# A change to a kernel

A Trainium2 kernel in raw Bass. Each change is traced through the code before it is run; then its result is given, and at the end why.

## The kernel

This version passes the check below. Parts that the changes do not touch are left out, as marked.

~~~python
import concourse.bass as bass
from concourse import mybir
from contextlib import ExitStack
F32 = mybir.dt.float32
I32 = mybir.dt.int32
BF16 = mybir.dt.bfloat16
F16 = mybir.dt.float16
ALU = mybir.AluOpType
ACT = mybir.ActivationFunctionType
AXX = mybir.AxisListType.X
ds = bass.ds
SP = mybir.EngineType.SP
DVE = mybir.EngineType.DVE
POOL = mybir.EngineType.Pool
def build(nc, x, src, dst, W1, b1, W2, b2, ln1_g, ln1_b, ln2_g, ln2_b, ei_w1, ei_b1, ei_w2, ei_b2,
          eu_w1, eu_b1, eu_w2, eu_b2, lne_g, lne_b, ew_w, ew_b, L1_W, L1_b, out):
    P = 128
    N, D = x.shape
    E = src.shape[0]
    NT = -(-N // P)
    NPAD = NT * P
    FULL = N // NT
    REST = N - FULL * NT
    SUB = 4
    GE = SUB * P
    U = 4
    G = -(-E // (GE * U)) * U
    STEPS = G // U
    EPAD = G * GE
    GP = STEPS
    WIN = 32
    MAXR = N // WIN + 1
    NALL = NPAD + WIN
    SW = 32
    SMAXR = N // SW + 1
    HP = P // 2
    HT = NPAD // HP
    CW = 11
    CGE = 2 * P
    CG = 26
    CB = -(-E // (CGE * CG))
    CMAXR = N // CW + 1
    CT = 25
# ... lines 44 to 50 stand in the diff
    PR = ED + D
    K = G * SUB
    CREDIT = 4
    LN_EPS = 1e-5
    def done(i):
        return i + 1 + CREDIT
    ctx = ExitStack()
    with ctx:
        sb = lambda n, s, d=F32: ctx.enter_context(nc.sbuf_tensor(n, s, d))
        sem = lambda n: ctx.enter_context(nc.semaphore(n))
        dram = lambda n, s, d=F32: nc.dram_tensor(n, s, d, kind="Internal").ap()
        rel_d = dram("rel_d", (EPAD,))
        span_d = dram("span_d", (G,), I32)
        base_d = dram("base_d", (G,), I32)
        deg_d = dram("deg_d", (2, NPAD))
        srcp_d = dram("srcp_d", (EPAD,), BF16)
        kept_d = dram("kept_d", (G, P, SUB * D))
        cbase_d = dram("cbase_d", (QG,), I32)
        cspan_d = dram("cspan_d", (QG,), I32)
        cell_d = dram("cell_d", (P, K))
        x_d = dram("x_d", (NPAD, D))
        tab_p = dram("tab_p", (NPAD, ED + D))
        tab_q = dram("tab_q", (NALL, ED))
        tab_pr = dram("tab_pr", (NPAD, PR + D))
        tab_qs = dram("tab_qs", (NALL, PR))
        counts_sb = sb("counts", [P, NT * CN])
        x_sb = counts_sb[:, 0:NT * D].rearrange("p (t d) -> p t d", d=D)
        h_sb = sb("h_sb", [P, NT, D])
        area = counts_sb[:, NT * D:2 * NT * D]
        counts = counts_sb[:, :].bitcast(BF16).rearrange("p (b t n) -> p b t n", b=2, t=NT)
        big = area[:, :].rearrange("p (t d) -> p t d", d=D)
        rows_first = counts_sb[:, 0:2 * U * SUB * (ED + D)].rearrange("p (s u j f) -> p s u j f", s=2, u=U, j=SUB)
        rows_again = counts_sb[:, 0:2 * U * SUB * (PR + D)].rearrange("p (s u j f) -> p s u j f", s=2, u=U, j=SUB)
        assert 2 * U * SUB * (ED + D) <= NT * D and 2 * U * SUB * (PR + D) <= 2 * NT * D and WE <= P
        rows_kept = area[:, 0:2 * U * SUB * D].rearrange("p (s u e) -> p s u e", s=2, u=U)
        o1 = 2 * U * SUB * D
        hotp = area[:, o1:o1 + 2 * GE].bitcast(BF16).rearrange("p (s e) -> p s e", s=4)
        o2 = o1 + 2 * GE
        srcp_row = area[:, o2:o2 + 2 * GE].bitcast(BF16).rearrange("p (s e) -> p s e", s=4)
        assert o2 + 2 * GE <= NT * D
        spare = 2 * NT * D
        sw_ids = counts_sb[:, spare:spare + U * SUB * SW // 2].bitcast(F16).rearrange("p (w c) -> p w c", w=SW)
        spare += U * SUB * SW // 2
        dinv_h3 = counts_sb[:, spare:spare + 3 * HT // 2].bitcast(BF16).rearrange("p (k t) -> p k t", k=3)
        spare += 3 * HT // 2
        dinv_h = counts_sb[:, spare:spare + HT]
        rest_h = counts_sb[:, spare + HT:spare + 3 * HT].rearrange("p (k t) -> p k t", k=2)
        spare += 3 * HT
        fold = counts_sb[:, spare:spare + SW]
        spare += SW
        assert spare <= NT * CN and 3 * HT % 2 == 0
        pieces = sb("pieces", [P, 3 * NT * D // 2 + 2 * 2 * (P + CELLS + 1) // 2])
        h3 = pieces[:, 0:3 * NT * D // 2].bitcast(BF16).rearrange("p (k t d) -> p k t d", k=3, d=D)
        o4 = 3 * NT * D // 2
        hit_p = pieces[:, o4:o4 + 2 * P].bitcast(BF16).rearrange("p (s j n) -> p s j n", s=2, j=2)
        o4 += 2 * P
        hit_c = pieces[:, o4:o4 + 2 * (CELLS + 1)].bitcast(BF16).rearrange("p (s j n) -> p s j n", s=2, j=2)
        dist = pieces[:, 0:GE]
        o6 = GE
        win_hit = pieces[:, o6:o6 + U * SUB * SW // 2].bitcast(BF16).rearrange("p (w c) -> p w c", w=SW)
        o6 += U * SUB * SW // 2
        rel_h = pieces[:, o6:o6 + K // 2].bitcast(F16)
        o6 += K // 2
        hotw = pieces[:, o6:o6 + 2 * U * SUB * SW].rearrange("p (s w c) -> p s w c", s=2, w=SW)
        o6 += 2 * U * SUB * SW
        parts = pieces[:, o6:o6 + 2 * U * D].rearrange("p (s f) -> p s f", s=2)
        o6 += 2 * U * D
        folded = pieces[:, o6:o6 + 2 * U * SW].rearrange("p (s w) -> p s w", s=2)
        o6 += 2 * U * SW
        junk = pieces[:, o6:o6 + U * SUB * HT].rearrange("p (j t) -> p j t", j=U * SUB)
        o6 += U * SUB * HT
        o5 = 0
        rel_rows = pieces[:, o5:o5 + 2 * U * GE].rearrange("p (s u e) -> p s u e", s=2, u=U)
        o5 += 2 * U * GE
        rel_row = rel_rows[ED:WE, :, :, :]
        srct = sb("srct", [P, K])
        iota_t = sb("iota_t", [P, HT])
        neg_p = sb("neg_p", [P, 1])
        s_off = sb("s_off", [P, 1])
        wd = sb("wd", [P, U * SUB])
        wr = sb("wr", [P, U * SUB])
        acc = sb("acc", [P, NALL])
        rel = sb("rel", [P, K])
# ... lines 134 to 140 stand in the diff
        hot = pieces[:, o9:o9 + U * SUB * WIN].rearrange("p (w c) -> p w c", w=WIN)
        o9 += U * SUB * WIN
        win = tmpb[:, 0:2 * U * PR].rearrange("p (s u f) -> p s u f", s=2, u=U)
        wu = sb("wu", [ED, D])
        wts = sb("wts", [P, U, SUB, 2])
        st16 = sb("st16", [P, U * SUB, 6])
        zw16 = sb("zw16", [P, U * SUB])
        zl16 = sb("zl16", [P, U * SUB])
        v16 = sb("v16", [P, U * SUB])
        t16 = sb("t16", [P, U * SUB])
        stage = sb("stage", [P, 2, P])
        tT = pieces[:, o5:o5 + U * GE].rearrange("p (u e) -> p u e", u=U)
        o5 += U * GE
        te = pieces[:, o9:o9 + 2 * SUB * ED].rearrange("p (s j f) -> p s j f", s=2, j=SUB)
        o9 += 2 * SUB * ED
        uT = pieces[:, o5:o5 + 2 * GE].rearrange("p (s e) -> p s e", s=2)
        o5 += 2 * GE
        assert o5 <= o_idx and o6 <= o_idx and o9 <= 3 * NT * D // 2 + 2 * P + 2 * (CELLS + 1) and 2 * U * PR <= K
        base_sb = sb("base_sb", [1, QG], I32)
        cell_ids = sb("cell_ids", [P, CELLS + 1], F16)
        part_ids = sb("part_ids", [P, P], BF16)
        staged_sums = sb("staged_sums", [P, 2, CN])
        iota_row0 = sb("iota_row0", [P, WIN])
        iota_row = sb("iota_row", [P, WIN])
        iota_i = sb("iota_i", [P, WIN], I32)
        iota_c = sb("iota_c", [P, 1], I32)
        iota_col0 = sb("iota_col0", [P, 1])
        iota_col = sb("iota_col", [P, 1])
        ident = sb("ident", [P, P])
        neg_top = sb("neg_top", [1, 1])
        rounds_sb = sb("rounds_sb", [1, 6], I32)
        s1 = sb("s1", [P, NT])
        s2 = sb("s2", [P, NT])
        dinv = sb("dinv", [P, NT])
        cinv = sb("cinv", [P, NT])
        w_pq = sb("w_pq", [P, 2 * ED])
        w1 = sb("w1", [P, D])
        w2 = sb("w2", [P, D])
        u12 = sb("u12", [P, 2 * D])
        u3 = sb("u3", [ED, D])
        l1a = sb("l1a", [P, D])
        l1b = sb("l1b", [P, D])
        rowv = sb("rowv", [P, 7, D])
        eub1 = sb("eub1", [P, 1])
        wz = sb("wz", [P, ED + 1])
        wv = sb("wv", [P, ED + 1])
        wl4 = sb("wl4", [P, SUB, ED])
        wwb = sb("wwb", [ED, P])
        pq_bias = sb("pq_bias", [P, 2 * ED])
        eiw = sb("eiw", [ED, ED])
        eib2 = sb("eib2", [ED, 2])
        eub2 = sb("eub2", [ED, 1])
        ewT = sb("ewT", [ED, P])
        ezT = sb("ezT", [ED, P])
        euwT = sb("euwT", [ED, P])
        lvec = sb("lvec", [ED, 4])
        ewb = sb("ewb", [P, 1])
        ewl = sb("ewl", [P, 1])
        zb = sb("zb", [P, 1])
        hsgw = sb("hsgw", [P, 1])
        ones = sb("ones", [ED, P])
        prod = sb("prod", [ED, 2])
        eps_ln = sb("eps_ln", [P, 1])
        pb = lambda n: ctx.enter_context(nc.psum_tensor(n, [P, 512], F32))
        pt = [pb("pt0"), pb("pt1")]
        pu = [pb("pu0"), pb("pu1")]
        pz = [pb("pz0"), pb("pz1")]
        pd = [pb("pd0"), pb("pd1")]
        s_load = sem("loaded")
        s_store = sem("stored")
        s_pool = sem("pool_step")
        s_dve = sem("dve_step")
        s_act = sem("act_step")
        s_pe = sem("pe_step")
        s_idx = sem("idx_copied")
        s_gat = [[sem(f"rows_in{s}_{u}") for u in range(U)] for s in range(2)]
        s_win = [[sem(f"window_in{s}_{u}") for u in range(U)] for s in range(2)]
        s_hotT = sem("hotT_ready")
        s_hot = sem("hot_ready")
        s_t = sem("t_done")
# ... lines 221 to 281 left out
        all_sems = [s_load, s_store, s_pool, s_dve, s_act, s_pe, s_idx, *sum(s_gat, []), *sum(s_win, []), s_hotT, s_hot, s_t,
# ... lines 283 to 288 left out
        assert sorted(s.num for s in all_sems) == list(range(all_sems[0].num, all_sems[0].num + len(all_sems)))
# ... lines 290 to 311 left out
        cells_i = pieces[:, 0:CELLS + 1].bitcast(I32)
        parts_i = pieces[:, CELLS + 1:CELLS + 1 + P].bitcast(I32)
        o7 = CELLS + 1 + P
        iota_ti = pieces[:, o7:o7 + HT].bitcast(I32)
        sw_i = pieces[:, o7 + HT:o7 + HT + U * SUB * SW].bitcast(I32)
        assert o7 + HT + U * SUB * SW <= 2 * GE + GROW
        ROUND = 1.5 * 2.0 ** 23
        gdst_i = acc[0:GP, 0:GROW].bitcast(I32)
        grel_q = acc[0:GP, 0:GROW]
        gdst = acc[0:GP, GROW:2 * GROW]
        gsrc_i = acc[0:GP, 2 * GROW:3 * GROW].bitcast(I32)
# ... lines 323 to 333 left out
        assert o8 <= o_idx
        gsrcp = tmpb[0:GP, 0:GROW // 2].bitcast(BF16)
        cell_cols = rawz
        span_row = ew[0:1, 0:G].bitcast(I32)
# ... lines 338 to 340 left out
        gint = s2[0:GP, 0:2 * U].bitcast(I32)
        cint = s2[0:GP, 8:8 + 2 * QS].bitcast(I32)
# ... lines 343 to 358 left out
        with nc.Block() as block:
            @block.gpsimd
            def _(pool):
# ... lines 362 to 370 left out
                nc.gpsimd.iota(iota_ti, pattern=[[1, HT]], base=0, channel_multiplier=0).then_inc(s_pool, 1)
# ... lines 372 to 375 left out
                nc.gpsimd.iota(sw_i, pattern=[[1, SW], [0, U * SUB]], base=0, channel_multiplier=0).then_inc(s_pool, 1)
# ... lines 377 to 420 left out
            def _(act):
# ... lines 422 to 462 left out
                for f in range(0, 4 * NF):
                    dest = (idx_all, srct, rel, cell_cols)[f // NF]
# ... lines 465 to 529 left out
            def _(dve):
# ... lines 531 to 541 left out
                nc.vector.tensor_reduce(fold, ident[:, :].rearrange("p (j w) -> p w j", w=SW), axis=AXX, op=ALU.add)
# ... lines 543 to 548 left out
                rel_link(nc.vector.tensor_reduce(gmin, v, axis=AXX, op=ALU.min))
                rel_link(nc.vector.tensor_reduce(gmax, v, axis=AXX, op=ALU.max))
# ... lines 551 to 592 left out
                src_link(nc.vector.tensor_scalar(gq, gsrc, 1.0 / HT, None, ALU.mult))
# ... lines 594 to 602 left out
                src_link(nc.vector.scalar_tensor_tensor(gt, gq, -float(HT), gsrc, ALU.mult, ALU.add))
# ... lines 604 to 606 left out
                src_link(nc.vector.scalar_tensor_tensor(gt, gneg, float(HT), gt, ALU.mult, ALU.add))
                biased(5)
                src_link(nc.vector.tensor_tensor(gsrcp, gq, gneg, ALU.subtract))
                relq_link = chain(dve, s_relq)
                relc = gdst.rearrange("p (q e) -> p q e", e=CGE)
                biased(6)
                relq_link(nc.vector.tensor_reduce(cmin, relc, axis=AXX, op=ALU.min))
                biased(7)
                relq_link(nc.vector.tensor_reduce(cmax, relc, axis=AXX, op=ALU.max))
                biased(8)
                for q in range(QS):
                    relq_link(nc.vector.tensor_scalar(grel_q[:, q * CGE:(q + 1) * CGE], relc[:, q, :], cmin[:, q:q + 1],
                                                      None, ALU.subtract))
                biased(9)
                relq_link(nc.vector.tensor_tensor(cmax, cmax, cmin, ALU.subtract))
                relq_link(nc.vector.tensor_tensor(cbase.rearrange("p (u h) -> p u h", u=U),
                                                  cmin.rearrange("p (u h) -> p u h", u=U),
                                                  gmin.unsqueeze(2).broadcast_to([GP, U, QS // U]), ALU.add))
                relq_link(nc.vector.tensor_copy(cint[:, 0:QS], cbase))
                relq_link(nc.vector.tensor_copy(cint[:, QS:2 * QS], cmax))
                biased(10)
                biased(11)
                biased(12)
                nc.vector.tensor_tensor(eib2[:, 1:2], eib2[:, 0:1], eub2[:, :], ALU.add).then_inc(s_dve, 1)
                nc.vector.tensor_tensor(lvec[:, 3:4], lvec[:, 0:1], lvec[:, 2:3], ALU.mult).then_inc(s_dve, 1)
                dve.wait_ge(s_dve, 2)
                nc.vector.tensor_copy(prod[:, 0:1], lvec[:, 3:4])
                nc.vector.tensor_scalar(wwb[:, :], ones[:, :], lvec[:, 2:3], None, ALU.mult)
                nc.vector.tensor_scalar(ewT[:, ED:P], ones[:, 0:P - ED], eib2[:, 0:1], None, ALU.mult)
                nc.vector.tensor_scalar(ezT[:, ED:P], ones[:, 0:P - ED], eib2[:, 1:2], None, ALU.mult)
                nc.vector.tensor_tensor(prod[:, 1:2], lvec[:, 1:2], lvec[:, 2:3], ALU.mult)
                dve.wait_ge(s_t, 1)
                nc.vector.tensor_copy(ewT[:, 0:ED], pd[0][0:ED, 0:ED])
                nc.vector.tensor_copy(ezT[:, 0:ED], pd[0][0:ED, 0:ED])
                nc.vector.tensor_copy(euwT[:, :], pd[0][0:ED, 256:256 + P]).then_inc(s_dve, 1)
                dve.wait_ge(s_t, 2)
                nc.vector.tensor_copy(wu[:, :], pd[1][0:ED, 0:D])
                for j in range(SUB):
                    nc.vector.tensor_copy(wl4[:, j, :], pd[1][:, 256:256 + ED])
                nc.vector.tensor_tensor(zb[:, :], ewb[:, :], pd[1][:, 141:142], ALU.add)
                nc.vector.tensor_tensor(ewl[:, :], ewb[:, :], pd[1][:, 128:129], ALU.add)
                nc.vector.tensor_copy(wz[:, :], pd[1][:, 160:160 + ED + 1])
                nc.vector.tensor_copy(wv[:, ED:ED + 1], pd[1][:, 136:137])
                nc.vector.tensor_scalar(hsgw[:, :], pd[1][:, 140:141], 0.5, None, ALU.mult)
                nc.vector.tensor_tensor(eub1[:, :], eub1[:, :], pd[1][:, 144:145], ALU.add)
                dve.wait_ge(s_load, 32)
                link = chain(dve, s_pe)
                link(nc.vector.tensor_reduce(rounds_sb[:, 0:1], span_row, axis=AXX, op=ALU.max))
                link(nc.vector.tensor_scalar(rounds_sb[:, 1:2], rounds_sb[:, 0:1], 5, None, ALU.arith_shift_right))
                link(nc.vector.tensor_scalar(rounds_sb[:, 2:3], rounds_sb[:, 1:2], 1, None, ALU.add))
                link(nc.vector.tensor_reduce(rounds_sb[:, 4:5], base_sb[:, :], axis=AXX, op=ALU.max))
                top = neg_top[0:1, 0:1]
                link(nc.vector.tensor_copy(top, rounds_sb[:, 4:5]))
                link(nc.vector.tensor_scalar(top, top, -float(CW // 2), 1.0 / CW, ALU.add, ALU.mult))
                link(nc.vector.tensor_scalar(top, top, ROUND, ROUND, ALU.add, ALU.subtract))
                link(nc.vector.tensor_scalar(top, top, 1.0, None, ALU.add))
                link(nc.vector.tensor_copy(rounds_sb[:, 3:4], top))
        end_stage()
        rounds = nc.values_load(rounds_sb[0:1, 2:3], min_val=1, max_val=MAXR)
        count_rounds = nc.values_load(rounds_sb[0:1, 3:4], min_val=1, max_val=CMAXR)
        def reset_windows(clear_weights=False, clear_rows=0):
            with nc.Block() as block:
                @block.sync
                def _(sp):
                    sp.dma_start(base_sb[:, 0:G], base_d.rearrange("(o g) -> o g", o=1)).then_inc(s_load, 16)
                    sp.wait_ge(s_load, 16)
                @block.vector
                def _(dve):
                    nc.vector.tensor_copy(iota_row[:, :], iota_row0[:, :])
                    nc.vector.tensor_copy(iota_col[:, :], iota_col0[:, :])
                    nc.vector.memset(s_off[:, :], 0.0)
                    if clear_weights:
                        nc.vector.memset(ew[:, :], 0.0)
                    if clear_rows:
                        nc.vector.memset(acc[0:clear_rows, 0:NPAD], 0.0)
            end_stage()
        def next_windows(dve, link):
            link(nc.vector.tensor_scalar(iota_row[:, :], iota_row[:, :], float(WIN), None, ALU.add))
            link(nc.vector.tensor_scalar(iota_col[:, :], iota_col[:, :], float(WIN), None, ALU.add))
            link(nc.vector.tensor_scalar(base_sb[:, 0:G], base_sb[:, 0:G], WIN, NPAD, ALU.add, ALU.min))
        def keep_rows(sp, rows, it, par, k, u, keep):
            sp.wait_ge(s_gat[par][u], 16 * SUB * (k + 1))
# ... lines 689 to 702 stand in the diff
                        pool.nop(nofuse=True)
                        pool.wait_ge(s_keep[par][u], 16 * k)
                        pool.nop(nofuse=True)
# ... lines 706 to 719 stand in the diff
        def edge_round(update):
            width = PR if update else ED
            rows = rows_again if update else rows_first
            gtab, wtab = (tab_pr, tab_qs) if update else (tab_p, tab_q)
            used = s_u if update else s_t
            LINKS = 8
            with nc.Block() as block:
                @block.sync
                def _(sp):
                    def windows_of(it, par, k, u, firsts):
                        i = it * U + u
                        sp.dma_start(rel_row[:, par, u, :],
                                     rel_d[ds(i * GE, GE)].rearrange("(o e) -> o e", o=1)
                                     .broadcast_to([WIN, GE])).then_inc(s_win[par][u], 16)
                        sp.dma_start(win[ED:WE, par, u, 0:width], wtab[ds(firsts[u], WIN), :]
                                     ).then_inc(s_win[par][u], 16)
                    def first_windows(it, par):
                        firsts = bases_of(SP, it)
                        for u in range(U):
                            windows_of(it, par, 0, u, firsts)
                    def step(it, par, k):
                        firsts = bases_of(SP, it + 1)
                        for u in range(U):
                            keep_rows(sp, rows, it - 1, 1 - par, k - 1 + par, u, width)
                            sp.wait_ge(used, done((it - 1) * U + u))
                            windows_of(it + 1, 1 - par, k + par, u, firsts)
                    first_windows(0, 0)
                    first_windows(1, 1)
                    if not update:
                        rows_of = lambda d_: d_.rearrange("(p t) f -> p t f", t=NT)
                        sp.dma_start(rows_of(tab_pr)[:, :, 0:ED], big[:, :, 0:ED]).then_inc(s_store, 16)
                        sp.dma_start(rows_of(tab_qs[0:NPAD, :])[:, :, 0:ED], big[:, :, ED:2 * ED]).then_inc(s_store, 16)
                    with sp.Fori(0, (STEPS - 3) // 2) as q:
                        step(2 * q + 1, 1, q)
                        step(2 * q + 2, 0, q + 1)
                    step(STEPS - 2, 1, STEPS // 2 - 1)
                    for u in range(U):
                        keep_rows(sp, rows, STEPS - 2, 1, STEPS // 2 - 1, u, width)
                    for u in range(U):
                        keep_rows(sp, rows, STEPS - 1, 0, STEPS // 2, u, width)
                    if not update:
                        sp.wait_ge(s_store, 32)
                    for u in range(U):
                        sp.wait_ge(s_keep[0][u], 16 * (STEPS // 2 + 1))
                        sp.wait_ge(s_keep[1][u], 16 * (STEPS // 2))
                @block.gpsimd
                def _(pool):
                    gather_rows(pool, rows, gtab, width + D, used)
                @block.vector
                def _(dve):
                    def hotT_of(it, par, k, u):
                        i = it * U + u
                        dve.wait_ge(s_win[par][u], 32 * (k + 1))
                        dve.wait_ge(s_z, done(i - U))
                        nc.vector.tensor_scalar(
                            tT[ED:WE, u, :], rel_row[:, par, u, :],
                            iota_col[ED:WE, 0:1], None, ALU.is_equal).then_inc(s_hotT, 1)
                    def take_z(it, par, u):
                        i = it * U + u
                        if update:
                            dve.wait_ge(s_z, done(i))
                            z = pz[u % 2][:, 0:SUB * (ED + 1)].rearrange("p (j f) -> p j f", f=ED + 1)
                            for j in range(SUB):
                                nc.vector.bn_stats(st16[:, u * SUB + j, :], z[:, j, 0:ED])
                            nc.vector.tensor_copy(zw16[:, u * SUB:(u + 1) * SUB], z[:, :, ED]).then_inc(s_zcp, 1)
                        else:
                            dve.wait_ge(s_z, done(i))
                            dve.wait_ge(s_zcp, done(i - 2))
                            q = pz[u % 2][:, 0:SUB * ED].rearrange("p (j f) -> p j f", f=ED)
                            nc.vector.tensor_tensor(te[:, u % 2, :, :], rows[:, par, u, :, 0:ED], q, ALU.add
                                                    ).then_inc(s_t, 1)
                            dve.wait_ge(s_t, done(i))
                            nc.vector.scalar_tensor_tensor(te[:, u % 2, :, :].rearrange("p j f -> p (j f)"),
                                                           te[:, u % 2, :, :].rearrange("p j f -> p (j f)"), 0.0,
                                                           wl4[:, :, :].rearrange("p j f -> p (j f)"),
                                                           ALU.max, ALU.mult).then_inc(s_relu, 1)
                            dve.wait_ge(s_relu, done(i))
                            dve.wait_ge(s_sig, done(it - 1))
                            nc.vector.tensor_reduce(zl16[:, u * SUB:(u + 1) * SUB], te[:, u % 2, :, :],
                                                    axis=AXX, op=ALU.add).then_inc(s_zcp, 1)
# ... lines 800 to 819 left out
                    def hot_of(it):
                        dve.wait_ge(s_sum, done(it * U - 1))
                        nc.vector.tensor_tensor(
                            hot[:, :, :], iota_row[:, :].unsqueeze(2).broadcast_to([P, WIN, U * SUB]),
                            rel[:, ds(it * U * SUB, U * SUB)].unsqueeze(1).broadcast_to([P, WIN, U * SUB]),
                            ALU.is_equal).then_inc(s_hot, 1)
                    def keep_weights(it):
                        dve.wait_ge(s_sig, done(it))
                        nc.vector.tensor_copy(rawz[:, ds(it * U * SUB, U * SUB)],
                                              wts[:, :, :, 0].rearrange("p u j -> p (u j)")).then_inc(s_kept, 1)
                    def add(it, u, first):
                        i = it * U + u
                        a = acc[0:2, ds(first, WIN)]
# ... lines 833 to 836 left out
                    def step(it, par, k, behind, last):
                        if behind > 1:
                            keep_weights(it - 2)
                            firsts = bases_of(DVE, it - 2)
                        for u in range(U):
                            if update and not (last and u >= U - 2):
                                if u + 2 < U:
                                    hotT_of(it, par, k, u + 2)
                                else:
                                    hotT_of(it + 1, 1 - par, k + par, u + 2 - U)
                            take_z(it, par, u)
                            if behind > 1:
                                add(it - 2, u, firsts[u])
                            if behind > 0 and u == 0:
                                hot_of(it - 1)
                            if behind > 0 and update and u == 1:
                                scale(it - 1)
                        if update:
                            variance(it)
# ... lines 856 to 865 left out
                    with dve.Fori(0, (STEPS - 3) // 2) as q:
                        step(2 * q + 2, 0, q + 1, 2, False)
                        step(2 * q + 3, 1, q + 1, 2, False)
                    step(STEPS - 1, 0, STEPS // 2, 2, True)
                    if update:
                        scale(STEPS - 1)
                    for it in (STEPS - 2, STEPS - 1):
                        keep_weights(it)
                        firsts = bases_of(DVE, it)
                        for u in range(U):
                            add(it, u, firsts[u])
                            if it < STEPS - 1 and u == 0:
                                hot_of(it + 1)
                @block.tensor
                def _(pe):
                    def t_of(it, par, k, u):
                        i = it * U + u
                        pe.wait_ge(s_relu, done(i - 2))
                        pe.wait_ge(s_gat[par][u], 16 * SUB * (k + 1))
                        pe.nop(nofuse=True)
# ... lines 886 to 890 left out
                        pe.nop(nofuse=True)
# ... lines 892 to 928 left out
                    def q_of(it, par, k, u):
# ... lines 930 to 932 left out
                        pe.wait_ge(s_gat[par][u], 16 * SUB * (k + 1))
                        pe.nop(nofuse=True)
# ... lines 935 to 938 left out
                    def step(it, par, k, first, last):
                        for u in range(U):
                            if not update:
                                q_of(it, par, k, u)
                            elif u < U - 1:
                                t_of(it, par, k, u + 1)
                                z_of(it, u)
                                u_of(it, par, u + 1)
                            elif not last:
                                t_of(it + 1, 1 - par, k + par, 0)
                                z_of(it, u)
                                u_of(it + 1, 1 - par, 0)
                            else:
                                z_of(it, u)
                        if not first:
                            for u in range(U):
                                degree_of(it - 1, u)
# ... lines 956 to 961 left out
                    with pe.Fori(0, (STEPS - 3) // 2) as q:
                        step(2 * q + 1, 1, q, False, False)
                        step(2 * q + 2, 0, q + 1, False, False)
                    step(STEPS - 2, 1, STEPS // 2 - 1, False, False)
                    step(STEPS - 1, 0, STEPS // 2, False, True)
                    for u in range(U):
                        degree_of(STEPS - 1, u)
                @block.scalar
                def _(act):
# ... lines 971 to 1005 left out
                    def step(it, par, k, first, last=False):
                        for u in range(U):
                            if not update and u + 2 < U:
                                hotT_by_distance(it, par, k, u + 2)
                            elif not update and not last:
                                hotT_by_distance(it + 1, 1 - par, k + par, u + 2 - U)
                            if update:
                                relus(it, u)
                            if update and u == 0 and not first:
                                root_of(it - 1)
                            if u == 2 and not first:
                                weights_of(it - 1)
# ... lines 1018 to 1022 left out
                    with act.Fori(0, (STEPS - 3) // 2) as q:
                        step(2 * q + 1, 1, q, False)
                        step(2 * q + 2, 0, q + 1, False)
                    step(STEPS - 2, 1, STEPS // 2 - 1, False)
                    step(STEPS - 1, 0, STEPS // 2, False, True)
                    if update:
                        root_of(STEPS - 1)
                    weights_of(STEPS - 1)
# ... lines 1031 to 1042 left out
        def sum_kept_round(x_again=False):
# ... lines 1044 to 1052 left out
            def two_by_two(eng, step):
                step(0, 0, 0, 0, STEPS)
                with eng.Fori(0, (STEPS - 3) // 2) as q:
                    step(2 * q + 1, 1, q, 1, STEPS)
                    step(2 * q + 2, 0, q + 1, 1, STEPS)
                step(STEPS - 2, 1, (STEPS - 3) // 2, 1, 2)
                step(STEPS - 1, 0, (STEPS - 1) // 2, 1, 1)
            with nc.Block() as block:
                @block.sync
                def _(sp):
                    def load(it, par):
                        for q in range(PAIRS):
                            sp.wait_ge(s_sq, done(it * PAIRS + q - 2 * PAIRS))
                            for h in range(2):
                                sp.dma_start(srcp_row[h * HP:(h + 1) * HP, par * PAIRS + q, :],
                                             srcp_d[ds((it * U + 2 * q + h) * GE, GE)].rearrange("(o e) -> o e", o=1)
                                             .broadcast_to([HP, GE])).then_inc(s_win[par][q], 16)
                        for u in range(U):
                            i = it * U + u
                            sp.wait_ge(s_sum, sums_to(i - 2 * U))
                            sp.dma_start(rows_kept[:, par, u, :], kept_d[ds(i, 1), :, :].rearrange("o p f -> (o p) f")
                                         ).then_inc(s_gat[par][u], 16)
                    def step(it, par, k, before, left):
                        if left > 1:
                            load(it + 1, 1 - par)
# ... lines 1078 to 1085 left out
                def _(act):
# ... lines 1087 to 1105 left out
                    def stage_folded(it, par):
                        act.wait_ge(s_fold, done(it))
                        act.wait_ge(s_acc, done((it - 2) * U + U - 1 + U))
                        nc.scalar.activation(folded[:, par, :], fold_bank[par][:, 0:U * SW], ACT.Copy).then_inc(s_staged, 1)
                    def step(it, par, k, before, left):
                        if before:
                            stage_parts(it - 1, 1 - par)
                        if left > 2:
                            one_hots(it + 2, par, k + 1)
                        if before:
                            stage_folded(it - 1, 1 - par)
# ... lines 1117 to 1119 left out
                    stage_parts(STEPS - 1, 0)
                    stage_folded(STEPS - 1, 0)
                @block.tensor
                def _(pe):
# ... lines 1124 to 1126 left out
                    def look(it, par):
                        for q in range(PAIRS):
# ... lines 1129 to 1132 left out
                            for j in range(SUB):
                                for k in range(3):
                                    for h in range(2):
                                        mm = nc.tensor.matmul(looked[2 * q + h][:, j * HT:(j + 1) * HT],
# ... lines 1137 to 1141 left out
                    def sums(it, par, k):
                        pe.wait_ge(s_hot, done(it))
                        pe.wait_ge(s_stage, done(it - 2))
                        for u in range(U):
                            pe.wait_ge(s_gat[par][u], 16 * (k + 1))
                            for j in range(SUB):
                                nc.tensor.matmul(parts_bank[par][j * SW:(j + 1) * SW, u * D:(u + 1) * D],
# ... lines 1149 to 1151 left out
                    def fold_windows(it, par):
                        pe.wait_ge(s_stage, done(it))
                        pe.wait_ge(s_staged, done(it - 2))
                        for u in range(U):
                            mm = nc.tensor.matmul(fold_bank[par][:, u * SW:(u + 1) * SW], parts[:, par, u * D:(u + 1) * D],
                                                  fold, start=True, stop=True)
                        mm.then_inc(s_fold, 1)
                    def step(it, par, k, before, left):
                        if left > 1:
                            look(it + 1, 1 - par)
                        sums(it, par, k)
                        if before:
                            fold_windows(it - 1, 1 - par)
                    look(0, 0)
                    two_by_two(pe, step)
                    fold_windows(STEPS - 1, 0)
                @block.vector
                def _(dve):
# ... lines 1170 to 1172 left out
                    link(nc.vector.tensor_scalar(rel_h, rel[:, :], s_off[:, 0:1], 2.0 * SW, ALU.subtract, ALU.min))
                    def window_hits(it):
                        dve.wait_ge(s_hot, done(it - 1))
                        nc.vector.tensor_tensor(win_hit, sw_ids,
                                                rel_h[:, ds(it * NS, NS)].unsqueeze(1).broadcast_to([P, SW, NS]),
                                                ALU.is_equal).then_inc(s_hit, 1)
                    def pick(it, u):
# ... lines 1180 to 1182 left out
                        for j in range(SUB):
                            last = nc.vector.scalar_tensor_tensor(
                                junk[:, u * SUB + j, :], iota_t[:, :], srct[:, ds(i * SUB + j, 1)],
                                looked[u][:, j * HT:(j + 1) * HT], ALU.is_equal, ALU.mult,
                                accum_out=wd[:, u * SUB + j:u * SUB + j + 1])
                        last.then_inc(s_pick, 1)
                    def weigh(it):
                        dve.wait_ge(s_pick, done(it * U + U - 1))
                        nc.vector.tensor_tensor(wr[:, :], wd[:, :], ew[:, ds(it * NS, NS)], ALU.mult).then_inc(s_w, 1)
                    def hot_of(it, par):
# ... lines 1193 to 1195 left out
                        nc.vector.tensor_tensor(hotw[:, par, :, :], win_hit,
                                                wr[:, :].unsqueeze(1).broadcast_to([P, SW, NS]),
                                                ALU.mult).then_inc(s_hot, 1)
                    def step(it, par, k, before, left):
                        window_hits(it)
                        for u in range(U):
                            pick(it, u)
                        weigh(it)
                        hot_of(it, par)
                    two_by_two(dve, step)
                @block.gpsimd
                def _(pool):
# ... lines 1208 to 1210 left out
                    def step(it, par, k, before, left):
                        pool.wait_ge(s_staged, done(it))
                        firsts = bases_of(POOL, it)
                        for u in range(U):
                            i = it * U + u
                            a = acc[:, ds(firsts[u], SW)]
                            pool.wait_ge(s_acc, done(i - 1 + U))
                            nc.gpsimd.tensor_tensor(a, a, folded[:, par, u * SW:(u + 1) * SW],
                                                    ALU.add).then_inc(s_acc, 1)
                    two_by_two(pool, step)
            end_stage()
            with nc.Block() as block:
                @block.vector
                def _(dve):
                    nc.vector.tensor_scalar(s_off[:, :], s_off[:, :], float(SW), None, ALU.add)
                    nc.vector.tensor_scalar(base_sb[:, 0:G], base_sb[:, 0:G], SW, NPAD, ALU.add, ALU.min)
            end_stage()
        def count_round():
# ... lines 1229 to 1231 left out
            with nc.Block() as block:
                @block.vector
                def _(dve):
# ... lines 1235 to 1241 left out
                    with dve.Fori(0, CB) as b:
                        for g in range(CG):
                            i = b * CG + g
                            dve.wait_ge(s_built, done(i - 2))
                            for j in range(2):
                                nc.vector.tensor_scalar(hit_p[:, g % 2, j, :], part_ids[:, :],
                                                        ew[:, ds(i * 2 + j, 1)], None, ALU.is_equal)
                                last = nc.vector.tensor_scalar(hit_c[:, g % 2, j, :], cell_ids[:, :],
                                                               code[:, ds(i * 2 + j, 1)], None, ALU.is_equal)
                            last.then_inc(s_hit, 1)
                @block.tensor
                def _(pe):
# ... lines 1254 to 1281 left out
                    with pe.Fori(1, CB // 2) as q:
# ... lines 1283 to 1287 left out
                def _(act):
# ... lines 1289 to 1310 left out
                    with act.Fori(1, CB // 2) as q:
# ... lines 1312 to 1316 left out
                def _(pool):
                    pool.sem_inc(s_acc, CREDIT + CG)
                    def batch(b, par):
                        pool.wait_ge(s_staged, done(b))
                        for g0 in range(0, CG, U):
                            n = min(U, CG - g0)
                            firsts = nc.values_load_multi_w_load_instructions(
                                base_sb[0:1, ds(b * CG + g0, n)], engines=(POOL,), min_val=0, max_val=NPAD)[1]
                            for g in range(g0, g0 + n):
                                a = acc[:, ds(firsts[g - g0], CW)]
# ... lines 1327 to 1329 left out
                    with pool.Fori(0, CB // 2) as q:
# ... lines 1331 to 1540 left out
        def finish_second():
            staged_, turned_, rest_, lanes, (mean_, gap_, var_, rstd_, shift_, *_) = room(area)
            code = tmpb
            with nc.Block() as block:
# ... lines 1545 to 1594 left out
                def _(dve):
# ... lines 1596 to 1616 left out
                    nc.vector.tensor_tensor(ew[:, :], idx_all, srct[:, :], ALU.subtract).then_inc(s_upper, 1)
# ... lines 1618 to 1717 left out
        def finish_last():
            staged_ = room(pieces)[0]
            norms, scales_ = s1, s2
            with nc.Block() as block:
# ... lines 1722 to 1730 left out
                def _(dve):
# ... lines 1732 to 1739 left out
                    def sum_squares(c):
                        a, n = CHUNKS[c]
                        dve.wait_ge(s_sq, c + 1)
                        nc.vector.tensor_reduce(norms[:, a:a + n], h_sb[:, a:a + n, :], axis=AXX, op=ALU.add).then_inc(s_stats, 1)
# ... lines 1744 to 1801 left out
        def transpose_project(source, weight=None, width=D, into=None, add=False, to_acc=False):
# ... lines 1803 to 1806 left out
            assert FULLS % 2 == 0 and FULLS > 2 and width <= P
            def slots(row, n):
                return row[:, 0:n * P].rearrange("p (t f) -> p t f", f=P)
            with nc.Block() as block:
                @block.tensor
                def _(pe):
# ... lines 1813 to 1832 left out
                    with pe.Fori(0, FULLS // 2 - 1) as q:
# ... lines 1834 to 1845 left out
                def _(dve):
                    dve.sem_inc(s_dve, CREDIT)
                    def one(b, par, n):
                        dve.wait_ge(s_pe, done(b))
                        if to_acc:
                            nc.vector.tensor_copy(
                                acc[:, 0:NPAD].rearrange("f (p t) -> f t p", t=NT)[:, ds(b * TB, n), :],
# ... lines 1853 to 1856 left out
                    with dve.Fori(0, FULLS // 2) as q:
# ... lines 1858 to 1862 left out
                def _(act):
# ... lines 1864 to 1866 left out
                    def fetch(b, par, n):
                        act.wait_ge(s_pe, done(b - 2))
                        act.nop(nofuse=True)
                        nc.scalar.activation(slots(staged[:, par, :], n), source[:, ds(b * TB, n), :],
                                             ACT.Copy).then_inc(s_stage, 1)
                    def take(b, par, n):
                        if not to_acc:
                            act.wait_ge(s_u, done(b))
                            act.nop(nofuse=True)
                            nc.scalar.activation(into[:, ds(b * TB, n), 0:width],
# ... lines 1877 to 1879 left out
                    with act.Fori(0, FULLS // 2 - 1) as q:
# ... lines 1881 to 1891 left out
        def degrees():
            with nc.Block() as block:
                @block.sync
                def _(sp):
# ... lines 1896 to 1899 left out
                    for h in range(2):
                        sp.dma_start(dinv_h[h * HP:(h + 1) * HP, :],
                                     deg_d[0, :].rearrange("(p t) -> p t", t=HT)).then_inc(s_load, 16)
# ... lines 1903 to 1924 left out
        def aggregate(x_again=False):
# ... lines 1926 to 1928 left out
            with nc.Fori(0, rounds):
                sum_kept_round(x_again)
        reset_windows(clear_weights=True, clear_rows=2)
        with nc.Fori(0, rounds):
# ... lines 1933 to 1936 left out
        with nc.Fori(0, rounds):
# ... lines 1938 to 1940 left out
        with nc.Fori(0, count_rounds):
# ... lines 1942 to 1962 left out
~~~

## The check

Each version is built for the chip and then run in the instruction-level simulator with its race detector on. The run must end, and the outputs must be finite and agree with the reference within bounds. A version can fail by a data race, a semaphore race, a deadlock, NaN or inf, wrong values, a read of memory that it has not written, or a refusal by the build. The simulator fills memory that was never written with NaN and refuses most reads of bytes that still belong to an earlier tile. The race detector takes semaphore waits and drains, with what follows from them, as order. Queue order serves between TensorE's matmuls and transposes, except in the row-tile case below; on another engine it does not order a compute instruction's write after an earlier compute instruction's read, whatever the distance. It also counts as data races, when nothing orders them, two engines on one PSUM bank and 32-partition quadrant, reads included; two matmuls from different row tiles of one tiling mode into one bank and quadrant; and two Pool instructions in which different Q7 cores both read or both write the same 16 partitions, the cores being counted from each operand's start partition. A wait on an engine's compute instruction covers its earlier compute instructions. Most reads of SBUF or PSUM bytes last written under another tensor's name are refused, padding included.

## Change 1, to the kernel above

~~~diff
--- before.py
+++ after.py
@@ -44,7 +44,7 @@
     CELLS = NT * CW
     CN = CG * CW
     QG = G * GE // CGE
-    assert SUB * SW == P and STEPS % 2 == 1 and SUB * HT <= 512
+    assert SUB * SW == P and STEPS % 4 == 1 and SUB * HT <= 512
     assert CB * CG <= QG and CB % 2 == 1 and CG % 2 == 0 and CGE <= 256
     ED = ei_w2.shape[0]
     WE = ED + WIN
@@ -134,7 +134,7 @@
         ew = sb("ew", [P, K])
         rawz = sb("rawz", [P, K])
         tmpb = sb("tmpb", [P, K])
-        idx = sb("idx", [P, 2, U * SUB], I32)
+        idx = sb("idx", [P, 4, U * SUB], I32)
         o_idx = 3 * NT * D // 2 - K
         idx_all = pieces[:, o_idx:o_idx + K].bitcast(I32)
         o9 = 3 * NT * D // 2
@@ -689,14 +689,17 @@
             sp.dma_start(kept_d[ds(it * U + u, 1), :, :].rearrange("o p (j d) -> (o p) j d", d=D),
                          rows[:, par, u, :, keep:keep + D]).then_inc(s_keep[par][u], 16)
         def gather_rows(pool, rows, table, width, free):
-            def step(it, par, k, first):
+            def indices_of_two(it, k, half, first, n=2):
                 if not first:
-                    for u in range(U):
-                        pool.wait_ge(s_gat[par][u], 16 * SUB * k)
+                    for s in range(2):
+                        for u in range(U):
+                            pool.wait_ge(s_gat[s][u], 16 * SUB * (k - 1))
                     pool.nop(nofuse=True)
-                nc.gpsimd.tensor_copy(idx[:, par, :], idx_all[:, ds(it * U * SUB, U * SUB)]).then_inc(s_idx, 1)
-                pool.wait_ge(s_idx, it + 1)
+                nc.gpsimd.tensor_copy(idx[:, 2 * half:2 * half + n, :].rearrange("p s c -> p (s c)"),
+                                      idx_all[:, ds(it * U * SUB, n * U * SUB)]).then_inc(s_idx, 1)
+                pool.wait_ge(s_idx, k + 1)
                 pool.nop(nofuse=True)
+            def step(it, par, k, half, first):
                 for u in range(U):
                     if not first:
                         pool.wait_ge(free, done((it - 2) * U + u))
@@ -706,14 +709,21 @@
                     for j in range(SUB):
                         pool.indirect_dma_start(
                             out=rows[:, par, u, j, 0:width], out_offset=None, in_=table,
-                            in_offset=bass.IndirectOffsetOnAxis(ap=idx[:, par, u * SUB + j:u * SUB + j + 1], axis=0)
+                            in_offset=bass.IndirectOffsetOnAxis(ap=idx[:, 2 * half + par, u * SUB + j:u * SUB + j + 1], axis=0)
                         ).then_inc(s_gat[par][u], 16)
-            step(0, 0, 0, True)
-            step(1, 1, 0, True)
-            with pool.Fori(0, (STEPS - 3) // 2) as q:
-                step(2 * q + 2, 0, q + 1, False)
-                step(2 * q + 3, 1, q + 1, False)
-            step(STEPS - 1, 0, STEPS // 2, False)
+            def two(it, k, half, first):
+                indices_of_two(it, k, half, first)
+                step(it, 0, k, half, first)
+                step(it + 1, 1, k, half, first)
+            two(0, 0, 0, True)
+            indices_of_two(2, 1, 1, True)
+            step(2, 0, 1, 1, False)
+            step(3, 1, 1, 1, False)
+            with pool.Fori(0, (STEPS - 5) // 4) as q:
+                two(4 * q + 4, 2 * q + 2, 0, False)
+                two(4 * q + 6, 2 * q + 3, 1, False)
+            indices_of_two(STEPS - 1, STEPS // 2, 0, False, 1)
+            step(STEPS - 1, 0, STEPS // 2, 0, False)
         def bases_of(eng, it):
             return nc.values_load_multi_w_load_instructions(
                 base_sb[0:1, ds(it * U, U)], engines=(eng,), min_val=0, max_val=NALL - WIN)[1]
~~~

### Trace

**1. The hunks in order.**
- Hunk 1 changes the assert `STEPS % 2 == 1` to `STEPS % 4 == 1`.
- Hunk 2 grows `idx` from `[P, 2, U*SUB]` to `[P, 4, U*SUB]` int32, so from 128 to 256 bytes per partition.
- Hunk 3 moves the index copy out of `step` into `indices_of_two`. One Pool copy now fills two 16-column slots. The `s_gat` wait covers both parities at `16*SUB*(k-1)`, and the `s_idx` wait becomes `k + 1`.
- Hunk 4 makes the gathers read `idx[:, 2*half + par, ...]` and rearranges the trips: one pair, one hand-written pair, a loop over two pairs, then a single tail step.

**2. The assert.** STEPS is `-(-E // 2048)`, and E is not printed. The other asserts narrow it. QG is 8·STEPS and CB is ceil(E/6656), with `CB * CG <= QG` and CB odd. CB = 5 then needs STEPS = 17, CB = 15 needs 49, CB = 21 needs 69, CB = 31 needs 101 and CB = 37 needs 121, and all of these are 1 mod 4. CB = 7, 13, 23 and 39 give 23, 43, 75 and 127, which are 3 mod 4. `2 * U * PR <= K` asks for K = 16·STEPS of at least 8·PR, which removes small values. The input shape decides the rest. Nothing printed makes the assert fail, and several admissible values satisfy it. This remains a residual risk.

**3. Coverage of the trips.** STEPS = 101 is taken as an example. `two(0, 0, 0, True)` issues steps 0 and 1, and the hand-written pair issues 2 and 3. The loop has (101-5)//4 = 24 trips. Trip q = 0 issues 4, 5, 6 and 7, trip 12 issues 52 to 55, and trip 23 issues 96 to 99. The tail issues 100 with k = 50. Every step occurs once, in order, with k = it//2 and par = it%2, as `keep_rows`, `t_of` and `q_of` expect. The half is k%2: k = 2q+2 uses 0, k = 2q+3 uses 1, and tail k = 50 is even and uses 0. The mod-4 assert makes STEPS//2 even. Coverage is complete.

**4. Indices written and read.** The copy writes `idx[:, 2*half:2*half+n, :]`, flattened to n·16 columns, from `idx_all[:, ds(it*16, n*16)]`. Slot 2·half receives step `it` and slot 2·half+1 receives `it+1`. Step `it` has par 0 and reads slot 2·half; step `it+1` has par 1 and reads the next slot. For pair k = 3, half 1, columns 96..127 go to slots 2 and 3, used by steps 6 and 7. The tail reads columns 1600..1615 of K = 1616 into slot 0 only, and par 0 reads slot 0. With n = 2 the largest start is 98·16 = 1568, ending at 1600. No access leaves either tensor, and no slot is read before its write.

**5. The copy's completion.** Each copy carries `.then_inc(s_idx, 1)`, now one per pair. Pair 0 waits for 1, pair 1 for 2, pair k for k+1 and the tail for 51. That wait matches exactly the increments made so far, because the next copy is issued only after it. Leaving `it + 1` would have hung at pair 1; the new count does not. The gathers sit behind this wait and a `nop`, so the index bytes are in SBUF before they are used. No other printed line waits on `s_idx`.

**6. Can a copy overwrite indices still being read?** Pair k writes the half last read by pair k-2. Each step adds 4·16 = 64 to `s_gat[par][u]`. Completion of pairs 0..k-2 is therefore 64·(k-1) on each of the eight semaphores, and `pool.wait_ge(s_gat[s][u], 16 * SUB * (k - 1))` asks for that. For k = 2 the value is 64, so steps 0 and 1 are complete. For k = 3 it is 128, so steps 2 and 3 are complete before half 1 is rewritten. In the loop's trip q = 12, k = 26 waits for 1600 and frees half 0 from pair 24. Tail k = 50 waits for 3136 = 64·49, so pair 48 is complete. Both parities are waited on, because one copy replaces both slots. The write after read is closed.

**7. Can increments of pair k-1 meet that wait wrongly?** When pair k's copy waits, pair k-1 has gathers in flight on the same semaphores. The Trainium skill's DMA page warns that two DMAs sharing a semaphore can fill each other's count. Question: could pair k-1 supply part of 64·(k-1) while a pair k-2 engine lags? Before issuing pair k-1 on `[par][u]`, Pool executes `pool.wait_ge(s_keep[par][u], 16 * (k-1))`. That keep DMA was issued by SP only after `sp.wait_ge(s_gat[par][u], 16 * SUB * (k-1))`, with no newer gather outstanding on that semaphore. All 64·(k-1) increments are thus known complete before pair k-1's first increment can exist. For k = 2, steps 2 and 3 waited for `s_keep >= 16` in both parities and for each u, which proves 64. The new wait is already met and cannot be met ambiguously.

**8. The removed wait.** The old step waited for `s_gat[par][u] >= 64*k` before gathering trip k, and this also kept gathers of successive trips apart in `rows`. The remaining gates are `free` at `done((it-2)*U+u)` and `s_keep[par][u] >= 16*k`. The second implies that SP saw 64·k on that semaphore and that the keep DMA finished reading the slot. So trip k's write follows trip k-1's gather write and its keep read. The consumers' waits of 64·(k+1) on PE and SP still count one trip ahead at most. Nothing that relied on the removed wait is uncovered.

**9. The unguarded second copy.** `indices_of_two(2, 1, 1, True)` has no `s_gat` wait and runs while gathers 0 and 1 read slots 0 and 1. It writes slots 2 and 3, disjoint bytes with no earlier reader in this round. `edge_round` repeats inside a runtime loop; the lines around its end are left out, but the original's first copies already ran unguarded at the same point. Steps 2 and 3 themselves pass `first=False` and keep their slot waits.

**10. Deadlock.** SP's keep for trip k needs gathers of trip k and the weights chain; the `s_idx` wait ahead of the gathers is met by the copy issued just before it. Pool's new pair wait is met already by step 7. Preparing `it+1`'s indices before issuing `it` needs only `idx_all`, which is ready. Step 2 needs `s_keep[0][u] >= 16`, supplied once step 0 is gathered. No cycle appears.

**11. Operands, cores and space.** The copy is int32 SBUF to int32 SBUF on Pool, contiguous on both sides. Both operands start at partition 0, so each Q7 core keeps its own 16 partitions. `idx_all` lies at `o_idx`, above the `o5`, `o6` regions by the assert, and the edge round's `hot` starts at `3*NT*D//2`, past its end, with `te` behind it; its bytes are unchanged. Growth is 128 bytes per partition. The total cannot be formed without N and D.

**12. Forecast.** No fault was found. The riskiest new access is the copy over a half whose earlier gathers read it, closed by the `s_gat` wait on both parities at `16 * SUB * (k - 1)` and made unambiguous by `s_keep`. Residual doubt lies in the unseen STEPS and in how strictly the detector treats a wait beneath in-flight DMA increments. The version is expected to pass.

Verdict before the run: it passes the check (chance of passing: 88 in 100).

### Result

The version passed the check. It also gave the right result on a Trainium2 chip.

## Why change 1 passed

A near version failed with a data race:

~~~text
RaceCondition: Single-core race (core 0)
WRITE(idx) without proper synchronization with prior op READ(idx) that updates rows_in0_0 to 16, but this WRITE only waited on rows_in0_0 >= 0.
Prior Instruction I-1446 :  PL DMACopy out=[dt.float32@counts_set:[[14014, 128], [1, 192]]] in=[dt.float32@tab_p_set:[[192, 6272], [1, 192]], dt.int32@idx_set:[[32, 128], [1, 1]], R[Pool_last_index_1444]] queue=qPoolDynamic mode=Copy oob_is_err=True cce_op=AluOpType.bypass single_packet=False ant_dge_precooked=False  update:S[rows_in0_0]+=16
[cut]
~~~

From that version to this one (the hunks that bear on the fault; one other is left out):

~~~diff
--- before.py
+++ after.py
@@ -135,5 +135,5 @@
         rawz = sb("rawz", [P, K])
         tmpb = sb("tmpb", [P, K])
-        idx = sb("idx", [P, 2, U * SUB], I32)
+        idx = sb("idx", [P, 4, U * SUB], I32)
         o_idx = 3 * NT * D // 2 - K
         idx_all = pieces[:, o_idx:o_idx + K].bitcast(I32)
@@ -690,11 +690,15 @@
                          rows[:, par, u, :, keep:keep + D]).then_inc(s_keep[par][u], 16)
         def gather_rows(pool, rows, table, width, free):
-            def step(it, par, k, first, pairs=2):
-                if par == 0:
-                    n = pairs * U * SUB
-                    nc.gpsimd.tensor_copy(idx[:, 0:pairs, :].rearrange("p s c -> p (s c)"),
-                                          idx_all[:, ds(it * U * SUB, n)]).then_inc(s_idx, 1)
-                    pool.wait_ge(s_idx, k + 1)
+            def indices_of_two(it, k, half, first, n=2):
+                if not first:
+                    for s in range(2):
+                        for u in range(U):
+                            pool.wait_ge(s_gat[s][u], 16 * SUB * (k - 1))
                     pool.nop(nofuse=True)
+                nc.gpsimd.tensor_copy(idx[:, 2 * half:2 * half + n, :].rearrange("p s c -> p (s c)"),
+                                      idx_all[:, ds(it * U * SUB, n * U * SUB)]).then_inc(s_idx, 1)
+                pool.wait_ge(s_idx, k + 1)
+                pool.nop(nofuse=True)
+            def step(it, par, k, half, first):
                 for u in range(U):
                     if not first:
@@ -706,12 +710,19 @@
                         pool.indirect_dma_start(
                             out=rows[:, par, u, j, 0:width], out_offset=None, in_=table,
-                            in_offset=bass.IndirectOffsetOnAxis(ap=idx[:, par, u * SUB + j:u * SUB + j + 1], axis=0)
+                            in_offset=bass.IndirectOffsetOnAxis(ap=idx[:, 2 * half + par, u * SUB + j:u * SUB + j + 1], axis=0)
                         ).then_inc(s_gat[par][u], 16)
-            step(0, 0, 0, True)
-            step(1, 1, 0, True)
-            with pool.Fori(0, (STEPS - 3) // 2) as q:
-                step(2 * q + 2, 0, q + 1, False)
-                step(2 * q + 3, 1, q + 1, False)
-            step(STEPS - 1, 0, STEPS // 2, False, 1)
+            def two(it, k, half, first):
+                indices_of_two(it, k, half, first)
+                step(it, 0, k, half, first)
+                step(it + 1, 1, k, half, first)
+            two(0, 0, 0, True)
+            indices_of_two(2, 1, 1, True)
+            step(2, 0, 1, 1, False)
+            step(3, 1, 1, 1, False)
+            with pool.Fori(0, (STEPS - 5) // 4) as q:
+                two(4 * q + 4, 2 * q + 2, 0, False)
+                two(4 * q + 6, 2 * q + 3, 1, False)
+            indices_of_two(STEPS - 1, STEPS // 2, 0, False, 1)
+            step(STEPS - 1, 0, STEPS // 2, 0, False)
         def bases_of(eng, it):
             return nc.values_load_multi_w_load_instructions(
~~~

The likeliest break is the new Pool copy over index slots that in-flight gathers still read. One copy now fills two slots, but `idx` has four. Pair k writes `2 * half:2 * half + n`, the half last read by pair k-2. Before it, `pool.wait_ge(s_gat[s][u], 16 * SUB * (k - 1))` runs for both parities. For k = 2 that is 64, so steps 0 and 1 have finished. The count cannot be filled by pair k-1, because each of its gathers first waited `s_keep[par][u]` at `16 * k` (its own k), which SP reaches only after its own `s_gat` wait. The pair-1 copy has no wait but writes slots 2 and 3, which no earlier gather of the round reads.

The near version had `idx` as `[P, 2, U * SUB]` and copied into `idx[:, 0:pairs, :]` every pair with no `s_gat` wait. The message names WRITE(idx) against the DMACopy read of `idx_set` with row step 32 that raises rows_in0_0 to 16, while the write waited only for >= 0. That gather is the first of step 0; the writer is likely the copy for pair 1. The deciding rule comes from the message and the stated check: a Pool copy's write after an earlier gather's read needs a semaphore wait or an explicit drain, or what follows from them, and Pool queue order does not supply it. The Trainium skill's DMA page likewise makes the full completion count the available order.

The trace in hindsight. Steps 6 and 7 decided it: the two-pair distance, the wait on both parities, and the `s_keep` gate that keeps the count unambiguous. Recounted for 101 steps: 24 loop trips, 1600 at k = 26, 3136 at k = 50, and 51 for the tail's `s_idx` wait; all agree. The pass settles step 2's doubt: STEPS is 1 mod 4 for these inputs, though 101 was only an example. It also settles step 12's doubt about the detector, and the build fits the 128 extra bytes that step 11 could not total. Step 9 rested partly on left-out lines at the end of `edge_round`; its claim of disjoint slots stands on printed code.

To carry over. When one copy comes to refill several index slots read by in-flight indirect DMAs, check that it targets slots other than those still being read, and that a wait for the full completion count, an explicit Pool drain, or what follows from them, covers every gather that last read the slots it fills.
